# A change to a kernel

A Trainium2 kernel in raw Bass. Each change is traced through the code before it is run; then its result is given, and at the end why.

## The inputs

From the reference program:

~~~python
kernel_name = 'mk_seq_postln_d1_jaxref_r4_f4245a'
_drawn_inputs = setup_inputs
def setup_inputs(seed: int=0):
    np.random.seed(seed)
    _w = jnp.asarray
    def _L0_attn_setup():
        import jax, jax.numpy as jnp
        import numpy as np
        HIDDEN = 1024
        NUM_HEADS = 32
        HEAD_DIM = HIDDEN // NUM_HEADS
        B, S = (2, 256)
        def _alibi_slopes(n):
            start = 2.0 ** (-2.0 ** (-(np.log2(n) - 3)))
            return np.array([start ** (i + 1) for i in range(n)], dtype=np.float32)
        key = jax.random.key(seed)
        k1, k2, k3, k4 = jax.random.split(key, 4)
        hidden_states = jax.random.normal(k1, (B, S, HIDDEN), jnp.float32)
        Wq = jax.random.normal(k2, (HIDDEN, HIDDEN), jnp.float32) * 0.02
        Wkv = jax.random.normal(k3, (HIDDEN, 2 * HEAD_DIM), jnp.float32) * 0.02
        Wo = jax.random.normal(k4, (HIDDEN, HIDDEN), jnp.float32) * 0.02
        return {'hidden_states': hidden_states, 'Wq': Wq, 'Wkv': Wkv, 'Wo': Wo}
    _L0_attn_in = _L0_attn_setup()
    def _L0_ffn_setup():
        import jax, jax.numpy as jnp
        import numpy as np
        RANKS = (8, 16, 32, 64)
        TOPK = 1
        SCALING = 1.0 / 4
        key = jax.random.key(seed)
        ks = jax.random.split(key, 7)
        D_IN, D_OUT, MAX_R, N_RANKS = (1024, 1024, 64, len(RANKS))
        B_, S_ = (4, 512)
        return {'hidden_states': jax.random.normal(ks[0], (B_, S_, D_IN), jnp.float32), 'W': jax.random.normal(ks[1], (D_OUT, D_IN), jnp.float32) * 0.02, 'b': jax.random.normal(ks[2], (D_OUT,), jnp.float32) * 0.02, 'A': jax.random.normal(ks[3], (MAX_R, D_IN), jnp.float32) * 0.02, 'B': jnp.zeros((D_OUT, MAX_R), jnp.float32) + jax.random.normal(ks[4], (D_OUT, MAX_R), jnp.float32) * 0.02, 'gate_w': jax.random.normal(ks[5], (N_RANKS, D_IN), jnp.float32) * 0.02, 'gate_b': jax.random.normal(ks[6], (N_RANKS,), jnp.float32) * 0.02}
    _L0_ffn_in = _L0_ffn_setup()
    _d = {'L0_attn_hidden_states': _L0_attn_in['hidden_states'], 'L0_attn_Wq': _L0_attn_in['Wq'], 'L0_attn_Wkv': _L0_attn_in['Wkv'], 'L0_attn_Wo': _L0_attn_in['Wo'], 'L0_ffn_W': _L0_ffn_in['W'], 'L0_ffn_b': _L0_ffn_in['b'], 'L0_ffn_A': _L0_ffn_in['A'], 'L0_ffn_B': _L0_ffn_in['B'], 'L0_ffn_gate_w': _L0_ffn_in['gate_w'], 'L0_ffn_gate_b': _L0_ffn_in['gate_b']}
    _x0 = _d['L0_attn_hidden_states']
    _d['L0_attn_hidden_states'] = jax.random.normal(jax.random.fold_in(jax.random.key(seed), 1), (2, 2048, 1024), dtype=_x0.dtype)
    del _x0
    return _d
def setup_inputs(seed=0):
    import zlib
    import numpy as np
    out = dict(_drawn_inputs(seed))
    spreads = {}
    factors = {'L0_ffn_b': 3.406, 'L0_ffn_gate_b': 23.337}
    for name, (base, spread) in spreads.items():
        noise = np.random.default_rng([zlib.crc32(name.encode()), seed]).standard_normal(out[name].shape)
        drawn = base * np.exp(spread * noise) if base else spread * noise
        out[name] = jnp.asarray(drawn.astype(out[name].dtype))
    for name, factor in factors.items():
        out[name] = (out[name] * factor).astype(out[name].dtype)
    return out
~~~

## The kernel

This version passes the check below. Parts that the changes do not touch are left out, as marked.

~~~python
from contextlib import ExitStack
import numpy as np
import concourse.bass as bass
from concourse import mybir
ALU = mybir.AluOpType
ACT = mybir.ActivationFunctionType
AX = mybir.AxisListType
F32 = mybir.dt.float32
F32R = mybir.dt.float32r
BF16 = mybir.dt.bfloat16
I32 = mybir.dt.int32
P = 128
B, T, D = 2, 2048, 1024
NH, DH = 32, 32
DC = D // P
GH = P // DH
HG = NH // GH
QB = 512
NSEG = T // QB
QT = QB // P
SCALE = DH ** -0.5
EPS = 1e-5
MASKED = -1.0e30
START = 1
KR = 3 * DH + 1
RANKS = (8, 16, 32, 64)
NRK = len(RANKS)
RM = max(RANKS)
WX = D + RM + NRK
WCH = WX // 3
NTT = B * T // P
DIST0 = NSEG * QT - QT
def alibi_slopes(n):
    start = 2.0 ** (-2.0 ** (-(np.log2(n) - 3)))
    return [float(np.float32(start ** (i + 1))) for i in range(n)]
def ktiles(s):
    return QT * (s + 1)
TILES_B = HG * GH * sum(ktiles(s) for s in range(NSEG))
STEPS_B = TILES_B // GH
def tiles_before(s, u):
    return HG * GH * sum(ktiles(x) for x in range(s)) + u * (GH * ktiles(s))
def steps_before(s, u):
    return HG * sum(ktiles(x) for x in range(s)) + u * ktiles(s)
def parity(s, u0, n=3):
    return (HG * s + u0) % n
def parity_of(count):
    return count % 3
def a_chunks(s):
    return [(h, t, c, QB if c < s else (t + 1) * P) for c in range(s + 1) for h in range(GH) for t in range(QT)]
# ... lines 50 to 73 stand in the diff
        for h in range(GH):
            i = k * GH + h
# ... lines 76 to 86 stand in the diff
    nc.disable_value_cache = True
    slopes = alibi_slopes(NH)
    att = nc.dram_tensor("att_scratch", (B * NSEG * HG, QT, P, P), F32, kind="Internal").ap()
    slope_rows = nc.dram_tensor("slope_rows", (NH, QB), F32, kind="Internal").ap()
    xb = x.rearrange("b (s t p) d -> b s p t d", t=QT, p=P)
    xt = x.rearrange("b (i p) d -> (b i) p d", p=P)
    ot = out.rearrange("b (i p) d -> (b i) p d", p=P)
    wq_v = wq.rearrange("(c p) (g m) -> g p c m", p=P, m=P)
    wo_v = wo.rearrange("(c p) n -> c p n", p=P)
    w_v = w.rearrange("(o p) n -> o p n", p=P)
    with ExitStack() as ctx:
        def sem(name):
            return ctx.enter_context(nc.semaphore(name))
        def sb(c, name, shape, dt):
            return c.enter_context(nc.sbuf_tensor(name, shape, dt))
        def pb(c, name, shape, dt=F32):
            return c.enter_context(nc.psum_tensor(name, shape, dt))
        ident = sb(ctx, "ident", [P, P], F32)
        attention(nc, sb, pb, sem, slopes, xb, wq_v, wkv, att, slope_rows, ident)
        feed_forward(nc, sb, pb, sem, xt, ot, wo_v, w_v, bias, la, lb, gate_w, gate_b, att, ident)
def attention(nc, sb, pb, sem, slopes, xb, wq_v, wkv, att, slope_rows, ident):
    with ExitStack() as ctx:
        identb = sb(ctx, "identb", [P, P], BF16)
        maskb = sb(ctx, "maskb", [P, P], BF16)
# ... lines 111 to 116 stand in the diff
        slope_row = sb(ctx, "slope_row", [NH, QB], F32R)
        kpos_i = sb(ctx, "kpos_i", [P, T], I32)
        xs = sb(ctx, "xs", [P, QT, D], F32)
        xh = sb(ctx, "xh", [P, DC, QB], F32R)
        xl = sb(ctx, "xl", [P, DC, QB], F32R)
        wkv_raw = sb(ctx, "wkv_raw", [P, DC, 2 * DH], F32)
        wkvh = sb(ctx, "wkvh", [P, DC, P], F32R)
        wkvl = sb(ctx, "wkvl", [P, DC, P], F32R)
        wq_raw = sb(ctx, "wq_raw", [P, DC, P], F32)
        wqh = sb(ctx, "wqh", [P, DC, P], F32R)
        wql = sb(ctx, "wql", [P, DC, P], F32R)
        kmax = sb(ctx, "kmax", [P, T], F32R)
        kexp = sb(ctx, "kexp", [P, T], F32R)
# ... lines 130 to 137 stand in the diff
        shift_t = sb(ctx, "shift_t", [GH * QT, P], F32R)
        prob = [sb(ctx, f"prob{i}", [P, GH, QB], F32) for i in range(3)]
        o_sb = sb(ctx, "o_sb", [P, QB], F32)
        s_sb = sb(ctx, "s_sb", [P, QB], F32)
        r_sb = sb(ctx, "r_sb", [P, QB], F32)
        at_sb = sb(ctx, "at_sb", [P, QB], F32)
        ps_s = [pb(ctx, f"ps_s{i}", [P, QB]) for i in range(3)]
        ps_a = [pb(ctx, f"ps_a{i}", [P, QB]) for i in range(2)]
        ps_o = pb(ctx, "ps_o", [P, QB])
        ps_sum = pb(ctx, "ps_sum", [P, QB])
        ps_m = pb(ctx, "ps_m", [P, QB])
        counters = []
        def counter(name):
            counters.append(sem(name))
            return counters[-1]
        pool_c = sem("pool_c")
        vec_c = sem("vec_c")
# ... lines 155 to 159 left out
        wq_in = counter("wq_in")
# ... lines 161 to 164 left out
        kv_hi = counter("kv_hi")
        kv_lo = counter("kv_lo")
        kv_done = counter("kv_done")
        vt_ps = counter("vt_ps")
        vt_done = counter("vt_done")
        wqh_done = counter("wqh_done")
        wql_done = counter("wql_done")
# ... lines 172 to 178 stand in the diff
        c_out = counter("c_out")
        c_in = counter("c_in")
        o_copied = counter("o_copied")
        r_done = counter("r_done")
        at_done = counter("at_done")
        at_out = counter("at_out")
        s_full = counter("s_full")
        e_done = counter("e_done")
# ... lines 187 to 194 stand in the diff
                prologue(b)
                for s in range(NSEG):
                    more = s + 1 < NSEG
                    if s == 0:
                        for u in range(HG - 2):
                            unit_step(b, s, u, u, plan_step(s, True, s, True, False, u > 0))
                    else:
# ... lines 202 to 204 left out
                    unit_step(b, s, HG - 2, HG - 2, plan_step(s, True, s, more, more, True))
                    unit_step(b, s, HG - 1, HG - 1, plan_step(s, more, s + 1, more, False, True))
                epilogue(b)
        def ahead(s, u, d, const):
            return (s, u + d) if const + d < HG else (s + 1, const + d - HG)
        def unit_no(b, s, u):
            return b * UB + (HG * s) + u
        with nc.Block() as start:
            @start.sync
            def _(sp):
                for c in counters:
                    sp.sem_inc(c, START)
        block = ctx.enter_context(nc.Block())
# ... lines 218 to 224 stand in the diff
                return qst[buf][3 * DH:KR].bitcast(F32)
# ... lines 226 to 244 stand in the diff
            def store_before(g):
                sp.wait_ge(at_done, START + g)
                sp.dma_start(att[g - 1].rearrange("t p q -> p t q"),
                             at_sb[:].rearrange("p (t q) -> p t q", t=QT)).then_inc(at_out, 16)
# ... lines 249 to 276 stand in the diff
            nc.gpsimd.memset(ident[:], 0.0).then_inc(pool_c, 1)
            nc.gpsimd.memset(identb[:], 0.0).then_inc(pool_c, 1)
            nc.gpsimd.memset(maskb[:], 0.0).then_inc(pool_c, 1)
            nc.gpsimd.memset(maskt[:], 0.0).then_inc(pool_c, 1)
            nc.gpsimd.memset(ones[:], 1.0).then_inc(pool_c, 1)
            nc.gpsimd.iota(dist_i[:], [[P, DIST0 + QT]], base=-P * DIST0, channel_multiplier=1).then_inc(pool_c, 1)
            pool.wait_ge(pool_c, 6)
            nc.gpsimd.iota(kpos_i[3 * DH:KR], [[1, T]], base=0, channel_multiplier=0).then_inc(pool_c, 1)
            pool.wait_ge(pool_c, 7)
            for m in (ident, identb):
                nc.gpsimd.affine_select(out=m[:], in_=m[:], compare_op=ALU.not_equal, fill=1.0, base=0,
                                        pattern=[[-1, P]], channel_multiplier=1).then_inc(pool_c, 1)
            nc.gpsimd.affine_select(out=maskb[:], in_=maskb[:], compare_op=ALU.is_ge, fill=MASKED, base=0,
# ... lines 290 to 306 stand in the diff
            def split_x(b, s, j):
# ... lines 308 to 338 stand in the diff
                        slot = parity_of(steps_before(s, const) + k)
                        bank = parity_of(tiles_before(s, const) + GH * k + h)
                        act.wait_ge(s_full, START + b * TILES_B + tiles_before(s, u) + GH * k + h + 1)
                        if h == 0:
                            early = s == 0 and const == 0 and k < 3
                            act.wait_ge(pv_done, START + b * STEPS_B + (0 if early else steps_before(s, u) + k - 2))
                        nc.scalar.activation(prob[slot][:, h, c0:], ps_s[bank][:, c0:], ACT.Exp,
                                             bias=alibi_of(u, h, k - QT * s)).then_inc(e_done, 1)
                    if what == "OE":
                        act.wait_ge(pv_done, START + b * STEPS_B + steps_before(s, u) + ktiles(s))
                        act.wait_ge(at_done, START + g)
                        nc.scalar.activation(o_sb[:], ps_o[:], ACT.Copy).then_inc(o_copied, 1)
                        nc.scalar.activation(s_sb[:], ps_sum[:], ACT.Copy).then_inc(o_copied, 1)
            def alibi_of(u, h, dist_tiles):
# ... lines 353 to 358 stand in the diff
            for h in range(NH):
                nc.vector.memset(slope[:, h:h + 1], slopes[h]).then_inc(vec_c, 1)
            nc.vector.memset(kexp[3 * DH:KR].bitcast(F32), 1.0).then_inc(vec_c, 1)
            dve.wait_ge(pool_c, 7)
# ... lines 363 to 368 stand in the diff
            for t in range(QT):
                nc.vector.tensor_copy(slope_row[:, t * P:(t + 1) * P], ps_m[0:NH, 0:P]).then_inc(vec_c, 1)
            dve.wait_ge(wkv_in, 16)
# ... lines 372 to 378 stand in the diff
                                        ALU.subtract).then_inc(vec_c, 1)
            nc.vector.tensor_tensor(wkvl[:, :, 3 * DH:P], wkv_raw[:, :, DH:2 * DH],
                                    wkvh[:, :, 3 * DH:P].bitcast(F32), ALU.subtract).then_inc(vec_c, 1)
            def split_x(b, s, j):
                n = DC * (b * NSEG + s) + j
                dve.wait_ge(xh_done, START + n + 1)
                nc.vector.tensor_tensor(xl[:, j], ps_m[:], xh[:, j].bitcast(F32), ALU.subtract).then_inc(xl_done, 1)
            def take_kv(b, s):
                sg = b * NSEG + s
                cols = slice(s * QB, (s + 1) * QB)
                dve.wait_ge(kv_ps, START + sg + 1)
                if s == 0:
                    dve.wait_ge(pv_done, START + b * STEPS_B)
                nc.vector.tensor_copy(kexp[0:3 * DH, cols], ps_m[0:3 * DH]).then_inc(kv_hi, 1)
                nc.vector.tensor_copy(vt_sb[3 * DH:P], ps_m[3 * DH:P]).then_inc(kv_hi, 1)
                dve.wait_ge(kv_hi, START + 2 * (sg + 1))
                nc.vector.tensor_tensor(kexp[DH:2 * DH, cols], ps_m[DH:2 * DH], kexp[DH:2 * DH, cols].bitcast(F32),
                                        ALU.subtract).then_inc(kv_lo, 1)
                dve.wait_ge(kv_lo, START + sg + 1)
                nc.vector.tensor_copy(kmax[0:3 * DH, cols], kexp[0:3 * DH, cols].bitcast(F32)).then_inc(kv_done, 1)
            def take_v(b, s):
                sg = b * NSEG + s
# ... lines 401 to 412 stand in the diff
                nc.vector.tensor_reduce(mxp[:, h * QT + t, c:c + 1], ps_a[i % 2][:, 0:cols], AX.X,
                                        ALU.max).then_inc(a_done, 1)
            def shifts(b, s, u):
                g = unit_no(b, s, u)
# ... lines 417 to 431 stand in the diff
                    dve.wait_ge(o_copied, START + 2 * g)
                    nc.vector.reciprocal(r_sb[:, cols], s_sb[:, cols]).then_inc(r_done, 1)
                else:
                    dve.wait_ge(r_done, START + QT * g)
                    dve.wait_ge(at_out, START + 16 * (g - 1))
                    nc.vector.tensor_tensor(at_sb[:], o_sb[:], r_sb[:], ALU.mult).then_inc(at_done, 1)
            def prologue(b):
                for j in range(DC):
                    split_x(b, 0, j)
# ... lines 441 to 447 stand in the diff
            def step(b, s, u, const, plan):
                i = 0
                for what, arg in plan:
                    if what == "X":
                        split_x(b, s + 1, arg)
                    if what == "KV":
                        take_kv(b, s + 1)
# ... lines 455 to 461 stand in the diff
                    if what == "C":
                        shifts(b, *ahead(s, u, 1, const))
                    if what == "R":
                        divide(unit_no(b, s, u), arg)
            def epilogue(b):
                for part in range(QT + 1):
                    divide(b * UB + UB, part)
            walk(dve, prologue, step, epilogue)
        @block.tensor
        def _(pe):
            pe.wait_ge(pool_c, 11)
            pe.wait_ge(vec_c, NH)
            nc.tensor.transpose(ps_m[0:NH, 0:P], slope[:], ident[:]).then_inc(pe_c, 1)
            pe.wait_ge(vec_c, VEC_C)
            def turn_x(b, s, j, g):
# ... lines 477 to 482 left out
                for t in range(QT):
                    last = nc.tensor.transpose(ps_m[:, t * P:(t + 1) * P], xs[:, t, j * P:(j + 1) * P], ident[:])
                last.then_inc(xt_ps, 1)
            def three(ps, wh, wl, mh, ml, start, stop):
                nc.tensor.matmul(ps, wh, mh, start=start, stop=False)
                nc.tensor.matmul(ps, wh, ml, start=False, stop=False)
                return nc.tensor.matmul(ps, wl, mh, start=False, stop=stop)
            def project_kv(b, s):
# ... lines 491 to 493 left out
                for j in range(DC):
                    last = three(ps_m[:], wkvh[:, j], wkvl[:, j], xh[:, j], xl[:, j], j == 0, j == DC - 1)
                last.then_inc(kv_ps, 1)
            def turn_v(b, s):
# ... lines 498 to 500 left out
                for t in range(QT):
                    last = nc.tensor.transpose(ps_m[:, t * DH:(t + 1) * DH], vt_sb[3 * DH:P, t * P:(t + 1) * P],
                                               ident[3 * DH:P, 3 * DH:P])
                last.then_inc(vt_ps, 1)
            def project_q(b, s, u, j):
                g = unit_no(b, s, u)
                if j == 0:
                    pe.wait_ge(wqh_done, START + g + 1)
                    pe.wait_ge(wql_done, START + g + 1)
                last = three(ps_m[:], wqh[:, j], wql[:, j], xh[:, j], xl[:, j], j == 0, j == DC - 1)
                if j == DC - 1:
                    last.then_inc(q_ps, 1)
            def scores_for_max(b, s, u, i, chunk, buf):
# ... lines 514 to 520 stand in the diff
                last = nc.tensor.matmul(ps[:, 0:cols], qst[buf][0:KR, h, t * P:(t + 1) * P],
                                        kmax[0:KR, c * QB:c * QB + cols], start=True, stop=c < s)
                if c == s:
# ... lines 524 to 530 stand in the diff
                    turn_x(b, 0, j, b * UB)
                project_kv(b, 0)
                turn_v(b, 0)
                for u in range(2):
# ... lines 535 to 546 stand in the diff
                buf = parity(s, const)
                i = 0
                for what, arg in plan:
                    if what == "X":
                        turn_x(b, s + 1, arg, g + 1)
                    if what == "KV":
                        project_kv(b, s + 1)
                    if what == "VT":
                        turn_v(b, s + 1)
                    if what == "Q":
                        if arg == 0 and ("VT", 0) in plan:
                            pe.wait_ge(vt_done, START + b * NSEG + s + 2)
                        elif arg == 0:
                            pe.wait_ge(c_out, START + g + 1)
                        project_q(b, *ahead(s, u, 2, const), arg)
                    if what == "A":
                        scores_for_max(b, *ahead(s, u, 1, const), i, arg, parity(s, const + 1))
# ... lines 564 to 570 stand in the diff
                    if what == "S":
                        k, h = arg
                        c0 = max(0, k - QT * s) * P
                        bank = parity_of(tiles_before(s, const) + GH * k + h)
                        if arg == (0, 0):
                            pe.wait_ge(c_in, START + 16 * (g + 1))
                        early = s == 0 and const == 0 and GH * k + h < 3
                        pe.wait_ge(e_done, START + b * TILES_B + (0 if early else tiles_before(s, u) + GH * k + h - 2))
                        diagonal = k >= QT * s
                        last = nc.tensor.matmul(ps_s[bank][:, c0:], kexp[0:KR, k * P:(k + 1) * P],
                                                qst[buf][0:KR, h, c0:], start=True, stop=not diagonal)
                        if diagonal:
# ... lines 583 to 602 stand in the diff
        woh = sb(ctx, "woh", [P, DC, D], F32R)
        wol = sb(ctx, "wol", [P, DC, D], F32R)
        wth = sb(ctx, "wth", [P, DC, WX], F32R)
        wtl = sb(ctx, "wtl", [P, DC, WX], F32R)
        bth = sb(ctx, "bth", [RM, D], F32R)
        btl = sb(ctx, "btl", [RM, D], F32R)
# ... lines 609 to 613 left out
        at_raw = sb(ctx, "at_raw", [P, HG, P], F32)
        ath = [sb(ctx, f"ath{i}", [P, HG, P], F32R) for i in range(2)]
        atl = [sb(ctx, f"atl{i}", [P, HG, P], F32R) for i in range(2)]
# ... lines 617 to 642 left out
        def counter(name):
            counters.append(sem(name))
            return counters[-1]
# ... lines 646 to 689 left out
        def turned(ps):
            return ps[:].rearrange("p a (k r) -> p (a k) r", r=P)
# ... lines 692 to 701 left out
        def _(sp):
# ... lines 703 to 725 left out
            att_tiles = att.rearrange("(a g) t p q -> a t p g q", g=HG)
# ... lines 727 to 741 left out
        def _(pool):
            nc.gpsimd.iota(col_i[:], [[1, RM]], base=-RANKS[0], channel_multiplier=0).then_inc(f_c, 1)
            for r in range(NRK - 1):
                nc.gpsimd.memset(rank_step[:, r:r + 1], float(RANKS[r + 1] - RANKS[r])).then_inc(f_c, 1)
# ... lines 746 to 753 left out
        def _(act):
            for c in range(RAW):
                if c < DC:
                    act.wait_ge(raw_in[c % 2], 16 * (c // 2 + 1))
                    nc.scalar.activation(woh[:, c], z_sb[c % 2][:], ACT.Copy).then_inc(raw_hi, 1)
                else:
                    act.wait_ge(raw_ps, c - DC + 1)
                    src = turned(ps_t if c % 2 else ps_y)
                    if c < 2 * DC:
                        o = c - DC
                        nc.scalar.activation(wth[:, :, o * P:(o + 1) * P], src, ACT.Copy).then_inc(raw_hi, 1)
                    elif c == 2 * DC:
                        nc.scalar.activation(wth[:, :, D:WX], src[:, :, 0:RM + NRK], ACT.Copy).then_inc(raw_hi, 1)
                    else:
                        nc.scalar.activation(bth[:].rearrange("r (o p) -> r o p", p=P), src[0:RM],
                                             ACT.Copy).then_inc(raw_hi, 1)
            def split_at(n, par):
                act.wait_ge(at_in, START + 16 * (n + 1))
                if_used_wait(act, n, par)
                nc.scalar.activation(ath[par][:], at_raw[:], ACT.Copy).then_inc(ath_done, 1)
# ... lines 774 to 780 left out
            def step(n, a, j, has_next, has_after):
                act.wait_ge(t_ps, START + n + 1)
                nc.scalar.activation(hth[:], turned(ps_t), ACT.Copy).then_inc(hth_done, 1)
# ... lines 784 to 786 left out
                nc.scalar.activation(tth[:], ps_l[0:RM, 0:P], ACT.Copy).then_inc(tth_done, 1)
# ... lines 788 to 792 left out
        def _(dve):
            for c in range(RAW):
                dve.wait_ge(raw_hi, c + 1)
                src = turned(ps_t if c % 2 else ps_y)
                if c < DC:
                    nc.vector.tensor_tensor(wol[:, c], z_sb[c % 2][:], woh[:, c].bitcast(F32),
                                            ALU.subtract).then_inc(raw_lo, 1)
                elif c < 2 * DC:
                    cols = slice((c - DC) * P, (c - DC + 1) * P)
                    nc.vector.tensor_tensor(wtl[:, :, cols], src, wth[:, :, cols].bitcast(F32),
                                            ALU.subtract).then_inc(raw_lo, 1)
                elif c == 2 * DC:
                    nc.vector.tensor_tensor(wtl[:, :, D:WX], src[:, :, 0:RM + NRK], wth[:, :, D:WX].bitcast(F32),
                                            ALU.subtract).then_inc(raw_lo, 1)
                else:
                    nc.vector.tensor_tensor(btl[:].rearrange("r (o p) -> r o p", p=P), src[0:RM],
                                            bth[:].rearrange("r (o p) -> r o p", p=P).bitcast(F32),
                                            ALU.subtract).then_inc(raw_lo, 1)
# ... lines 811 to 814 left out
            def split_at(n, par):
                dve.wait_ge(ath_done, START + n + 1)
                if_used_wait(dve, n, par)
                nc.vector.tensor_tensor(atl[par][:], at_raw[:], ath[par][:].bitcast(F32),
                                        ALU.subtract).then_inc(atl_done, 1)
            def norm(i, n, src, dst, done):
                s = ln[i]
                for k in range(2):
                    nc.vector.bn_stats(stat[i][:, k], src[:, k * 512:(k + 1) * 512]).then_inc(s["stat"], 1)
# ... lines 824 to 831 left out
                nc.vector.tensor_tensor(sq[i][:], inv[i][:], inv[i][:], ALU.mult).then_inc(s["sq"], 1)
                dve.wait_ge(s["sq"], START + n + 1)
                nc.vector.scalar_tensor_tensor(half[i][:], sq[i][:], -0.5, var[i][:], ALU.mult,
                                               ALU.mult).then_inc(s["half"], 1)
                dve.wait_ge(s["half"], START + n + 1)
                nc.vector.scalar_tensor_tensor(rstd[i][:], half[i][:], 1.5, inv[i][:], ALU.add,
                                               ALU.mult).then_inc(s["rstd"], 1)
                dve.wait_ge(s["rstd"], START + n + 1)
                nc.vector.tensor_scalar(dst, src, mv[i][:, 0:1], rstd[i][:, 0:1], ALU.subtract,
                                        ALU.mult).then_inc(done, 1)
# ... lines 842 to 850 left out
            def choose(n):
# ... lines 852 to 859 left out
                nc.vector.scalar_tensor_tensor(taken[:], gate[:, 0:NRK - 1], gate[:, NRK - 1:NRK], rank_step[:],
                                               ALU.is_lt, ALU.mult, accum_out=width[:]).then_inc(g_vec, 1)
                dve.wait_ge(g_vec, START + (NRK + 1) * (n + 1))
                nc.vector.scalar_tensor_tensor(t_sb[:], col[:], width[:, 0:1],
                                               ps_z[:, NZ - 1, last_piece:last_piece + RM],
                                               ALU.is_lt, ALU.mult).then_inc(t_done, 1)
                dve.wait_ge(tth_done, START + n + 1)
                nc.vector.tensor_tensor(ttl[:], ps_l[0:RM, 0:P], tth[:].bitcast(F32),
                                        ALU.subtract).then_inc(ttl_done, 1)
# ... lines 869 to 885 left out
            def step(n, a, j, has_next, has_after):
                dve.wait_ge(hth_done, START + n + 1)
                nc.vector.tensor_tensor(htl[:], turned(ps_t), hth[:].bitcast(F32), ALU.subtract).then_inc(htl_done, 1)
# ... lines 889 to 896 left out
        def _(pe):
            for c in range(DC, RAW):
                pe.wait_ge(raw_in[c % 2], 16 * (c // 2 + (2 if c == 2 * DC else 1)))
                pe.wait_ge(raw_lo, c - 1)
                raw, ps = z_sb[c % 2], ps_t if c % 2 else ps_y
                for k in range(DC):
                    dst = ps[:, k // QT, (k % QT) * P:(k % QT + 1) * P]
                    if c < 2 * DC:
                        last = nc.tensor.transpose(dst, raw[:, k * P:(k + 1) * P], ident[:])
                    elif c == 2 * DC:
                        last = nc.tensor.transpose(dst[:, 0:RM + NRK], raw[0:RM + NRK, k * P:(k + 1) * P],
                                                   ident[0:RM + NRK, 0:RM + NRK])
                    else:
                        last = nc.tensor.transpose(dst[0:RM], raw[:, k * RM:(k + 1) * RM], ident[:])
                last.then_inc(raw_ps, 1)
            pe.wait_ge(raw_lo, RAW)
            def first_product(n, par):
# ... lines 914 to 916 left out
                for half_no in range(2):
                    cols = slice(half_no * 512, (half_no + 1) * 512)
                    ps = ps_y[:, half_no]
                    for c in range(HG):
                        first, end = c == 0, c == HG - 1
                        nc.tensor.matmul(ps, ath[par][:, c], woh[:, c, cols], start=first, stop=False)
                        nc.tensor.matmul(ps, ath[par][:, c], wol[:, c, cols], start=False, stop=False)
                        last = nc.tensor.matmul(ps, atl[par][:, c], woh[:, c, cols], start=False, stop=end)
                last.then_inc(y_ps, 1)
            def second_product(n, p):
                ps = ps_z[:, p, 0:WCH]
                for c in range(DC):
                    nc.tensor.matmul(ps, hth[:, c], wth[:, c, piece(p)], start=c == 0, stop=False,
                                     skip_group_check=True)
                    nc.tensor.matmul(ps, hth[:, c], wtl[:, c, piece(p)], start=False, stop=False,
                                     skip_group_check=True)
                    last = nc.tensor.matmul(ps, htl[:, c], wth[:, c, piece(p)], start=False, stop=False,
                                            skip_group_check=True)
                return last
            def step(n, a, j, has_next, has_after):
                pe.wait_ge(h_done, START + n + 1)
                pe.wait_ge(htl_done, START + n)
                for k in range(DC):
                    last = nc.tensor.transpose(ps_t[:, k // QT, (k % QT) * P:(k % QT + 1) * P],
                                               h_sb[:, k * P:(k + 1) * P], ident[:])
                last.then_inc(t_ps, 1)
# ... lines 943 to 956 left out
                for p in range(NZ):
                    cols = slice(p * WCH, min(D, (p + 1) * WCH))
                    ps = ps_z[:, p, 0:cols.stop - cols.start]
                    nc.tensor.matmul(ps, tth[:], bth[:, cols], start=False, stop=False, skip_group_check=True)
                    nc.tensor.matmul(ps, tth[:], btl[:, cols], start=False, stop=False, skip_group_check=True)
                    last = nc.tensor.matmul(ps, ttl[:], bth[:, cols], start=False, stop=True,
                                            skip_group_check=True)
                last.then_inc(z_ps, 1)
# ... lines 965 to 967 left out
def kernel(**inputs):
# ... lines 969 to 972 left out
    for name in _INS:
        a = np.ascontiguousarray(inputs[name])
        arrays[f"in_{name}"] = a
        args.append(nc.dram_tensor(f"in_{name}", a.shape, mybir.dt.from_np(a.dtype), kind="ExternalInput").ap())
    out = nc.dram_tensor("out", (B, T, D), F32, kind="ExternalOutput").ap()
# ... lines 978 to 980 left out
~~~

## The check

Each version is built for the chip and then run in the instruction-level simulator with its race detector on. The run must end, and the outputs must be finite and agree with the reference within bounds. A version can fail by a data race, a semaphore race, a deadlock, NaN or inf, wrong values, a read of memory that it has not written, or a refusal by the build. The simulator fills memory that was never written with NaN and refuses most reads of bytes that still belong to an earlier tile. The race detector takes semaphore waits and drains, with what follows from them, as order. Queue order serves between TensorE's matmuls and transposes, except in the row-tile case below; on another engine it does not order a compute instruction's write after an earlier compute instruction's read, whatever the distance. It also counts as data races, when nothing orders them, two engines on one PSUM bank and 32-partition quadrant, reads included; two matmuls from different row tiles of one tiling mode into one bank and quadrant; and two Pool instructions in which different Q7 cores both read or both write the same 16 partitions, the cores being counted from each operand's start partition. A wait on an engine's compute instruction covers its earlier compute instructions. Most reads of SBUF or PSUM bytes last written under another tensor's name are refused, padding included.

## Change 1, to the kernel above

~~~diff
--- before.py
+++ after.py
@@ -50,24 +50,18 @@
 def plan_step(s, has_a, sa, has_q, prep, has_r):
     n = ktiles(s)
     slots = n * GH
-    last = slots - GH
     chunks = a_chunks(sa) if has_a else []
-    items = []
-    if prep:
-        items += [("X", j) for j in range(DC)] + [("KV", 0), ("VT", 0)]
-    pieces = DC
-    q_items = [("WS", 0)] + [("Q", j) for j in range(pieces)] + [("QE", 0)] if has_q else []
+    a_slots = slots - 6
     at = {}
-    first = 1
-    for i, x in enumerate(items):
-        at.setdefault(first + i * max(1, (last // 2) // max(1, len(items))) if items else 0, []).append(x)
-    q0 = max(at) + 1 if at else min(5, last // 2)
-    for i, x in enumerate(q_items):
-        at.setdefault(min(last - 1, q0 + i), []).append(x)
     for i, x in enumerate(chunks):
-        at.setdefault(min(last - 1, 1 + i * (last - 2) // len(chunks)), []).insert(0, ("A", x))
+        at.setdefault(i * a_slots // len(chunks), []).append(("A", x))
     if has_a:
-        at.setdefault(last, []).append(("C", 0))
+        at.setdefault(a_slots, []).append(("C", 0))
+    misc = [("X", j) for j in range(DC)] + [("KV", 0), ("VT", 0)] if prep else []
+    if has_q:
+        misc += [("Q", j) for j in range(DC)] + [("QE", 0), ("WS", 0)]
+    for i, x in enumerate(misc):
+        at.setdefault(min(a_slots - 1, 1 + i), []).append(x)
     out = []
     recip_at = {2: 0, 4: 1, 6: 2, 8: 3, 9: 4}
     for k in range(n):
@@ -76,11 +70,10 @@
             out.append(("S", (k, h)))
             if has_r and i in recip_at:
                 out.append(("R", recip_at[i]))
-            here = at.get(i, [])
-            out += [x for x in reversed(here) if x[0] == "A"] + [x for x in here if x[0] != "A"]
-        if k:
-            out.append(("PV", k - 1))
-    out.append(("PV", n - 1))
+            out += at.get(i, [])
+            if k and h % 2:
+                out.append(("PV" if h == 1 else "SM", k - 1))
+    out += [("PV", n - 1), ("SM", n - 1)]
     out.append(("OE", 0))
     return out
 def program(nc, x, wq, wkv, wo, w, bias, la, lb, gate_w, gate_b, out):
@@ -111,6 +104,7 @@
         maskt = sb(ctx, "maskt", [P, P], BF16)
         ones = sb(ctx, "ones", [P, DH], F32)
         slope = sb(ctx, "slope", [P, NH], F32)
+        slope4 = sb(ctx, "slope4", [P, NH, QT], F32)
         dist_i = sb(ctx, "dist_i", [P, DIST0 + QT], I32)
         dist = sb(ctx, "dist", [P, DIST0 + QT], F32)
         alibi = sb(ctx, "alibi", [P, NH, DIST0 + QT], F32)
@@ -130,8 +124,6 @@
         vt_sb = sb(ctx, "vt_sb", [P, QB], F32)
         val = sb(ctx, "val", [P, T // P, DH], F32)
         qst = [sb(ctx, f"qst{i}", [P, GH, QB], F32R) for i in range(3)]
-        qh = sb(ctx, "qh", [P, QB], F32R)
-        ql = sb(ctx, "ql", [P, QB], F32R)
         mxp = sb(ctx, "mxp", [P, GH * QT, NSEG], F32)
         mx = sb(ctx, "mx", [P, GH * QT], F32)
         shift = sb(ctx, "shift", [P, GH * QT], F32)
@@ -172,7 +164,8 @@
         q_ps = counter("q_ps")
         qh_done = counter("qh_done")
         ql_done = counter("ql_done")
-        q_in = counter("q_in")
+        slope_in = counter("slope_in")
+        again_in = counter("again_in")
         c_max = counter("c_max")
         c_vec = counter("c_vec")
         c_ps = counter("c_ps")
@@ -187,8 +180,7 @@
         a_full = counter("a_full")
         a_done = counter("a_done")
         pv_done = counter("pv_done")
-        QDMA = 3 * GH + 1
-        VEC_C = 2 * NH + 3 + QT + 8
+        VEC_C = 2 * NH + 3 + 2 * QT + 8
         UB = NSEG * HG
         def walk(eng, prologue, unit_step, epilogue):
             with eng.Fori(0, B) as b:
@@ -218,7 +210,7 @@
         @block.sync
         def _(sp):
             sp.dma_start(wkv_raw[:], wkv.rearrange("(c p) m -> p c m", p=P)).then_inc(wkv_in, 16)
-            sp.wait_ge(vec_c, 2 * NH + 3 + QT)
+            sp.wait_ge(vec_c, 2 * NH + 3 + 2 * QT)
             sp.dma_start(slope_rows, slope_row[:].bitcast(F32)).then_inc(rows_out, 16)
             sp.wait_ge(rows_out, 16)
             def last_row(buf):
@@ -226,19 +218,19 @@
             def load_x(b, s):
                 sp.wait_ge(xt_ps, START + DC * (b * NSEG + s))
                 sp.dma_start(xs[:], xb[b, s]).then_inc(x_in, 16)
-            def load_wq(b, s, u):
-                sp.wait_ge(wql_done, START + unit_no(b, s, u))
+            def load_wq(number, u):
+                sp.wait_ge(wql_done, START + number)
                 sp.dma_start(wq_raw[:], wq_v[u]).then_inc(wq_in, 16)
-            def stack_q(b, s, u, buf, old_tiles):
+            def put_slopes(b, s, u, buf, old_tiles):
                 g = unit_no(b, s, u)
                 sp.wait_ge(s_full, START + old_tiles)
-                sp.wait_ge(qh_done, START + g + 1)
-                sp.wait_ge(ql_done, START + g + 1)
-                sp.dma_start(last_row(buf), slope_rows[bass.ds(u * GH, GH)].rearrange("(a h) t -> a h t", a=1)).then_inc(q_in, 16)
-                for h in range(GH):
-                    for row, src in ((0, qh), (1, qh), (2, ql)):
-                        sp.dma_start(qst[buf][row * DH:(row + 1) * DH, h].bitcast(F32),
-                                     src[h * DH:(h + 1) * DH].bitcast(F32)).then_inc(q_in, 16)
+                sp.wait_ge(slope_in, START + 16 * g)
+                sp.dma_start(last_row(buf), slope_rows[bass.ds(u * GH, GH)].rearrange("(a h) t -> a h t", a=1)).then_inc(slope_in, 16)
+            def repeat_q(b, s, u, buf):
+                g = unit_no(b, s, u)
+                sp.wait_ge(qh_done, START + GH * (g + 1))
+                sp.wait_ge(again_in, START + 16 * g)
+                sp.dma_start(qst[buf][DH:2 * DH].bitcast(F32), qst[buf][0:DH].bitcast(F32)).then_inc(again_in, 16)
             def put_shift(b, s, u, buf):
                 sp.wait_ge(c_out, START + unit_no(b, s, u) + 1)
                 sp.dma_start(last_row(buf), shift_t[:].bitcast(F32)).then_inc(c_in, 16)
@@ -249,28 +241,33 @@
             def prologue(b):
                 load_x(b, 0)
                 for u in range(2):
-                    load_wq(b, 0, u)
-                    stack_q(b, 0, u, u, b * TILES_B)
+                    put_slopes(b, 0, u, u, b * TILES_B)
+                    load_wq(b * UB + u + 1, u + 1)
+                    repeat_q(b, 0, u, u)
                 put_shift(b, 0, 0, 0)
             def step(b, s, u, const, plan):
                 if ("QE", 0) in plan:
-                    load_wq(b, *ahead(s, u, 2, const))
+                    s2, u2 = ahead(s, u, 2, const)
+                    old = b * TILES_B + tiles_before(s, u)
+                    put_slopes(b, s2, u2, parity(s, const + 2), old)
+                    load_wq(unit_no(b, s, u) + 3, (u + 3) % HG)
                 if s == 0 and const == 0:
                     load_x(b, 1)
                 if const == HG - 1 and s + 2 < NSEG:
                     load_x(b, s + 2)
                 for what, arg in plan:
-                    if what == "R" and arg == 4:
+                    if what == "R" and arg == QT:
                         store_before(unit_no(b, s, u))
                     if what == "QE":
-                        s2, u2 = ahead(s, u, 2, const)
-                        stack_q(b, s2, u2, parity(s, const + 2), b * TILES_B + tiles_before(s, u))
+                        repeat_q(b, s2, u2, parity(s, const + 2))
                     if what == "C":
                         s1, u1 = ahead(s, u, 1, const)
                         put_shift(b, s1, u1, parity(s, const + 1))
             def epilogue(b):
                 store_before(b * UB + UB)
+            sp.dma_start(wq_raw[:], wq_v[0]).then_inc(wq_in, 16)
             walk(sp, prologue, step, epilogue)
+            sp.wait_ge(wq_in, START + 16 * (B * UB + 1))
             sp.wait_ge(at_out, START + 16 * B * UB)
         @block.gpsimd
         def _(pool):
@@ -290,17 +287,17 @@
                                     pattern=[[-1, P]], channel_multiplier=1).then_inc(pool_c, 1)
             nc.gpsimd.affine_select(out=maskt[:], in_=maskt[:], compare_op=ALU.is_ge, fill=MASKED, base=0,
                                     pattern=[[1, P]], channel_multiplier=-1).then_inc(pool_c, 1)
-            def split_wq(b, s, u):
-                g = unit_no(b, s, u)
-                pool.wait_ge(wqh_done, START + g + 1)
+            def split_wq(number):
+                pool.wait_ge(wqh_done, START + number + 1)
                 nc.gpsimd.tensor_tensor(wql[:], wq_raw[:], wqh[:].bitcast(F32), ALU.subtract).then_inc(wql_done, 1)
             def prologue(b):
                 for u in range(2):
-                    split_wq(b, 0, u)
+                    split_wq(b * UB + u + 1)
             def step(b, s, u, const, plan):
                 for what, arg in plan:
                     if what == "WS":
-                        split_wq(b, *ahead(s, u, 2, const))
+                        split_wq(unit_no(b, s, u) + 3)
+            split_wq(0)
             walk(pool, prologue, step, lambda b: None)
         @block.scalar
         def _(act):
@@ -308,31 +305,31 @@
                 n = DC * (b * NSEG + s) + j
                 act.wait_ge(xt_ps, START + n + 1)
                 nc.scalar.activation(xh[:, j], ps_m[:], ACT.Copy).then_inc(xh_done, 1)
-            def split_wq(b, s, u):
-                g = unit_no(b, s, u)
-                act.wait_ge(wq_in, START + 16 * (g + 1))
-                act.wait_ge(q_ps, START + g)
+            def split_wq(number):
+                act.wait_ge(wq_in, START + 16 * (number + 1))
+                act.wait_ge(q_ps, START + number)
                 nc.scalar.activation(wqh[:], wq_raw[:], ACT.Copy).then_inc(wqh_done, 1)
-            def take_q(b, s, u):
-                g = unit_no(b, s, u)
-                act.wait_ge(q_ps, START + g + 1)
-                act.wait_ge(q_in, START + 16 * QDMA * g)
-                nc.scalar.activation(qh[:], ps_m[:], ACT.Copy, scale=SCALE).then_inc(qh_done, 1)
+            def take_q(b, s, u, buf, old_tiles):
+                act.wait_ge(q_ps, START + unit_no(b, s, u) + 1)
+                act.wait_ge(s_full, START + old_tiles)
+                for h in range(GH):
+                    nc.scalar.activation(qst[buf][0:DH, h], ps_m[h * DH:(h + 1) * DH], ACT.Copy,
+                                         scale=SCALE).then_inc(qh_done, 1)
             def prologue(b):
                 for j in range(DC):
                     split_x(b, 0, j)
                 for u in range(2):
-                    split_wq(b, 0, u)
-                    take_q(b, 0, u)
+                    take_q(b, 0, u, u, b * TILES_B)
+                    split_wq(b * UB + u + 1)
             def step(b, s, u, const, plan):
                 g = unit_no(b, s, u)
                 for what, arg in plan:
                     if what == "X":
                         split_x(b, s + 1, arg)
                     if what == "WS":
-                        split_wq(b, *ahead(s, u, 2, const))
+                        split_wq(g + 3)
                     if what == "QE":
-                        take_q(b, *ahead(s, u, 2, const))
+                        take_q(b, *ahead(s, u, 2, const), parity(s, const + 2), b * TILES_B + tiles_before(s, u))
                     if what == "S":
                         k, h = arg
                         c0 = max(0, k - QT * s) * P
@@ -353,6 +350,7 @@
                 return alibi_c[:, bass.ds((u * GH + h) * (DIST0 + QT) + DIST0 + dist_tiles, 1)]
             alibi_c = alibi[:].rearrange("p h j -> p (h j)")
             act.wait_ge(vec_c, VEC_C)
+            split_wq(0)
             walk(act, prologue, step, lambda b: None)
         @block.vector
         def _(dve):
@@ -363,6 +361,9 @@
             nc.vector.tensor_copy(dist[:], dist_i[:]).then_inc(vec_c, 1)
             nc.vector.tensor_copy(kmax[3 * DH:KR], kpos_i[3 * DH:KR]).then_inc(vec_c, 1)
             dve.wait_ge(vec_c, NH + 3)
+            slope4_c = slope4[:].rearrange("p h t -> p (h t)")
+            for t in range(QT):
+                nc.vector.tensor_copy(slope4[:, :, t], slope[:]).then_inc(vec_c, 1)
             for h in range(NH):
                 nc.vector.tensor_scalar(alibi[:, h], dist[:], slopes[h], None, ALU.mult).then_inc(vec_c, 1)
             dve.wait_ge(pe_c, 1)
@@ -372,7 +373,7 @@
             for r in range(3):
                 nc.vector.tensor_copy(wkvh[:, :, r * DH:(r + 1) * DH], wkv_raw[:, :, 0:DH]).then_inc(vec_c, 1)
             nc.vector.tensor_copy(wkvh[:, :, 3 * DH:P], wkv_raw[:, :, DH:2 * DH]).then_inc(vec_c, 1)
-            dve.wait_ge(vec_c, 2 * NH + 3 + QT + 4)
+            dve.wait_ge(vec_c, 2 * NH + 3 + 2 * QT + 4)
             for r in range(3):
                 cols = slice(r * DH, (r + 1) * DH)
                 nc.vector.tensor_tensor(wkvl[:, :, cols], wkv_raw[:, :, 0:DH], wkvh[:, :, cols].bitcast(F32),
@@ -401,12 +402,13 @@
                 dve.wait_ge(vt_ps, START + sg + 1)
                 nc.vector.tensor_copy(val[:, s * QT:(s + 1) * QT], ps_m[:, 0:QT * DH].rearrange(
                     "p (t d) -> p t d", t=QT)).then_inc(vt_done, 1)
-            def take_q(b, s, u):
+            def take_q(b, s, u, buf):
                 g = unit_no(b, s, u)
-                dve.wait_ge(qh_done, START + g + 1)
-                dve.wait_ge(q_in, START + 16 * QDMA * g)
-                nc.vector.scalar_tensor_tensor(ql[:], ps_m[:], SCALE, qh[:].bitcast(F32), ALU.mult,
-                                               ALU.subtract).then_inc(ql_done, 1)
+                for h in range(GH):
+                    dve.wait_ge(qh_done, START + GH * g + h + 1)
+                    nc.vector.scalar_tensor_tensor(qst[buf][2 * DH:3 * DH, h], ps_m[h * DH:(h + 1) * DH], SCALE,
+                                                   qst[buf][0:DH, h].bitcast(F32), ALU.mult,
+                                                   ALU.subtract).then_inc(ql_done, 1)
             def maximum(b, s, u, i, chunk):
                 h, t, c, cols = chunk
                 dve.wait_ge(a_full, START + b * TILES_B + tiles_before(s, u) + i + 1)
@@ -417,15 +419,11 @@
                 dve.wait_ge(a_done, START + b * TILES_B + tiles_before(s, u) + GH * ktiles(s))
                 nc.vector.tensor_reduce(mx[:], mxp[:, :, 0:s + 1], AX.X, ALU.max).then_inc(c_max, 1)
                 dve.wait_ge(c_max, START + g + 1)
-                for h in range(GH):
-                    nc.vector.scalar_tensor_tensor(
-                        shift[:, h * QT:(h + 1) * QT], slope_four(u, h), float(QB * s), mx[:, h * QT:(h + 1) * QT],
-                        ALU.mult, ALU.subtract).then_inc(c_vec, 1)
+                nc.vector.scalar_tensor_tensor(shift[:], slope4_c[:, bass.ds(u * (GH * QT), GH * QT)], float(QB * s),
+                                               mx[:], ALU.mult, ALU.subtract).then_inc(c_vec, 1)
                 dve.wait_ge(c_ps, START + g + 1)
                 dve.wait_ge(c_in, START + 16 * g)
                 nc.vector.tensor_copy(shift_t[:], ps_m[0:GH * QT, 0:P]).then_inc(c_out, 1)
-            def slope_four(u, h):
-                return slope[:, bass.ds(u * GH + h, 1)].to_broadcast([P, QT])
             def divide(g, part):
                 if part < QT:
                     cols = slice(part * P, (part + 1) * P)
@@ -441,7 +439,7 @@
                 take_kv(b, 0)
                 take_v(b, 0)
                 for u in range(2):
-                    take_q(b, 0, u)
+                    take_q(b, 0, u, u)
                 for i, chunk in enumerate(a_chunks(0)):
                     maximum(b, 0, 0, i, chunk)
                 shifts(b, 0, 0)
@@ -455,7 +453,7 @@
                     if what == "VT":
                         take_v(b, s + 1)
                     if what == "QE":
-                        take_q(b, *ahead(s, u, 2, const))
+                        take_q(b, *ahead(s, u, 2, const), parity(s, const + 2))
                     if what == "A":
                         maximum(b, *ahead(s, u, 1, const), i, arg)
                         i += 1
@@ -514,7 +512,10 @@
                 h, t, c, cols = chunk
                 ps = ps_a[i % 2]
                 if i == 0:
-                    pe.wait_ge(q_in, START + 16 * QDMA * (unit_no(b, s, u) + 1))
+                    g = unit_no(b, s, u)
+                    pe.wait_ge(slope_in, START + 16 * (g + 1))
+                    pe.wait_ge(again_in, START + 16 * (g + 1))
+                    pe.wait_ge(ql_done, START + GH * (g + 1))
                     pe.wait_ge(kv_done, START + b * NSEG + s + 1)
                 early = isinstance(u, int) and s == 0 and u == 0 and i < 2
                 pe.wait_ge(a_done, START + b * TILES_B + (0 if early else tiles_before(s, u) + i - 1))
@@ -524,7 +525,7 @@
                     last = nc.tensor.matmul(ps[:, cols - P:cols], identb[:], maskb[:], start=False, stop=True)
                 last.then_inc(a_full, 1)
             def turn_shift(b, s, u):
-                pe.wait_ge(c_vec, START + GH * (unit_no(b, s, u) + 1))
+                pe.wait_ge(c_vec, START + unit_no(b, s, u) + 1)
                 nc.tensor.transpose(ps_m[0:GH * QT, 0:P], shift[:], ident[:]).then_inc(c_ps, 1)
             def prologue(b):
                 for j in range(DC):
@@ -535,12 +536,12 @@
                     if u == 0:
                         pe.wait_ge(vt_done, START + b * NSEG + 1)
                     else:
-                        pe.wait_ge(ql_done, START + b * UB + 1)
+                        pe.wait_ge(ql_done, START + GH * (b * UB + 1))
                     for j in range(DC):
                         project_q(b, 0, u, j)
                 for i, chunk in enumerate(a_chunks(0)):
                     scores_for_max(b, 0, 0, i, chunk, 0)
-                pe.wait_ge(ql_done, START + b * UB + 2)
+                pe.wait_ge(ql_done, START + GH * (b * UB + 2))
                 turn_shift(b, 0, 0)
             def step(b, s, u, const, plan):
                 g = unit_no(b, s, u)
@@ -564,7 +565,7 @@
                         i += 1
                     if what == "C":
                         if ("QE", 0) in plan:
-                            pe.wait_ge(ql_done, START + g + 3)
+                            pe.wait_ge(ql_done, START + GH * (g + 3))
                         else:
                             pe.wait_ge(c_out, START + g + 1)
                         turn_shift(b, *ahead(s, u, 1, const))
@@ -583,20 +584,20 @@
                             last = nc.tensor.matmul(ps_s[bank][:, c0:c0 + P], identb[:], maskt[:], start=False,
                                                     stop=True)
                         last.then_inc(s_full, 1)
-                    if what == "PV":
+                    if what in ("PV", "SM"):
                         k = arg
                         c0 = max(0, k - QT * s) * P
                         slot = parity_of(steps_before(s, const) + k)
                         pe.wait_ge(e_done, START + b * TILES_B + tiles_before(s, u) + GH * (k + 1))
-                        if k == 0:
+                        if k == 0 and what == "PV":
                             pe.wait_ge(vt_done, START + b * NSEG + s + 1)
                             pe.wait_ge(o_copied, START + 2 * g)
-                        for ps, weights in ((ps_o, val[:, k]), (ps_sum, ones[:])):
-                            for h in range(GH):
-                                last = nc.tensor.matmul(ps[h * DH:(h + 1) * DH, c0:], weights,
-                                                        prob[slot][:, h, c0:], start=k == 0,
-                                                        stop=k == ktiles(s) - 1)
-                        last.then_inc(pv_done, 1)
+                        ps, weights = (ps_o, val[:, k]) if what == "PV" else (ps_sum, ones[:])
+                        for h in range(GH):
+                            last = nc.tensor.matmul(ps[h * DH:(h + 1) * DH, c0:], weights, prob[slot][:, h, c0:],
+                                                    start=k == 0, stop=k == ktiles(s) - 1)
+                        if what == "SM":
+                            last.then_inc(pv_done, 1)
             walk(pe, prologue, step, lambda b: None)
 def feed_forward(nc, sb, pb, sem, xt, ot, wo_v, w_v, bias, la, lb, gate_w, gate_b, att, ident):
     with ExitStack() as ctx:
~~~

### Trace

1. The hunks in order.
- `plan_step`: new slots for A, C, X, KV, VT, Q, QE, WS; PV is split into PV (`ps_o`) and SM (`ps_sum`).
- SBUF: `slope4` added, `qh` and `ql` removed.
- Semaphores: `q_in` is replaced by `slope_in` and `again_in`; `QDMA` goes; `VEC_C` grows by QT.
- SP: `load_wq(number, u)`, `put_slopes`, `repeat_q`, an initial load of `wq_raw`, a final wait on `wq_in`.
- Pool and ACT: `split_wq(number)` runs one unit further ahead; ACT `take_q` writes `qst` directly.
- DVE: `slope4` copies, `take_q` per head, one shift instruction instead of four.
- PE: waits on `slope_in`, `again_in`, GH-scaled `ql_done`, unit-scaled `c_vec`; PV and SM apart, `pv_done` on SM.

2. Plan for s=0: n=4, slots=16, a_slots=10. With sa=0, sixteen chunks sit at `i * 10 // 16`, slots 0 to 9, in ascending i; C is at 10. Without prep, Q0..Q7 fall at 1..8 and QE and WS at 9. With prep, 20 items: X0..X7 at 1..8, KV at 9, and VT, Q0..Q7, QE, WS also at 9, in list order. For s=3, a_slots=58, QE is at 9 and WS at 10. QE always precedes C. Every engine walks the same list, so a cycle needs a wait on a later item.

3. `vec_c`: NH memsets, then 3, then QT `slope4` copies, NH alibi, QT `slope_row` copies: 2·32+3+8=75 before `wkvh`. SP waits for `2 * NH + 3 + 2 * QT`=75, DVE for 79, and VEC_C=83 after four `wkvl`. All agree. `slope4` reads `slope` after `dve.wait_ge(vec_c, NH + 3)`, and the wait for 79 completes it before any shift. Growth is 512 bytes against 4096 freed.

4. Does the merged shift keep its layout? `slope4_c` places head H, tile t at 4H+t. `bass.ds(u * 16, 16)` covers heads 4u..4u+3 with four copies each, matching `shift` column `h * QT + t` and `mx`. `c_vec` rises once per unit and PE waits `START + unit_no + 1`. The next write of `mx` and `shift` follows `dve.wait_ge(c_ps, ...)`. Closed.

5. Weight pipeline. Numbers: 0 before the walk; b·32+1 and b·32+2 in the prologue; then g+3 for the 30 steps that have QE, local units 0..29. The last of batch 0 is 32, and batch 1 continues at 33 and 34. Loads follow the same numbers, giving B·UB+1=65, as the final `wq_in` wait expects. The group is number mod 8: step u=5 loads `(5 + 3) % HG`=0, and g=29 (u=5) loads group 0 for batch 1. Prologue loads are groups 1 and 2, after group 0 is held.

6. Can a load overwrite `wq_raw` early? `sp.wait_ge(wql_done, START + number)` needs splits 0..number-1; each Pool split waited on its ACT split. Can a split overwrite `wqh` early? `act.wait_ge(q_ps, START + number)` needs projections 0..number-1; Pool inherits that through `wqh_done`. PE unit g waits `wqh_done` and `wql_done` at START+g+1, i.e. split g. In step g the SP waits for splits up to g+2, last made in step g-1 or the prologue. In the prologue, load 1 needs only split 0, and ACT makes split 1 after `take_q` of unit 0; PE then projects unit 1. No cycle appears.

7. For s>0 the unit may be a register, so `(u + 3) % HG` is then a modulo in a register expression. The loop is in lines left out, and the Trainium skill does not say how such an expression is built. This remains a small unknown, and no refusal follows from a printed line.

8. Query buffers: unit g+2 uses the buffer of g-1. Put with `old = tiles_before(s, u)`, both `put_slopes` and ACT `take_q` wait until all S of units before g are done. S(g-1) is the last reader. DVE follows through `qh_done`, and `repeat_q` follows `put_slopes` in SP and waits `qh_done` at GH·(unit+1). The DMA's earlier read of rows 0:32 was confirmed by `again_in` at PE before that unit's A, thus before its S. In batch 1, `b * TILES_B` covers all readers. No WAR race is left.

9. Row contents: rows 0:32 are q high, 32:64 a DMA copy, 64:96 q low, row 96 the slope. `kexp` holds k high, k low, k high, so the products match the old ones. The new copy is a plain one in rows of one tensor; its dim 0 carries the partitions on both sides. Before A of a unit, PE waits `slope_in` 16(g+1), `again_in` 16(g+1) and `ql_done` 4(g+1), so every row of KR is written. The shift DMA over row 96 waits `c_out`, which follows `c_max` and the maxima of A, so A's reads are over. S waits `c_in`.

10. Operand legality in `take_q`: ACT reads 32 partitions of `ps_m` at 32h and writes SBUF at 0. DVE reads one PSUM tensor at 32h and one SBUF tensor at 0, writing at 64. It has a single PSUM input, as the Trainium skill's "PSUM — Partial Sum Buffer" requires, and starts are on quadrants. Two SBUF inputs in different quadrants do not occur.

11. Do ACT and DVE collide on `ps_m`? ACT may be reading head h+1 or later while DVE reads head h, since `dve.wait_ge(qh_done, START + GH * g + h + 1)` puts ACT past h. The same skill page lets different quadrants of one bank be accessed together. Their `qst` bytes are also disjoint by head.

12. Other `ps_m` users. C waits `ql_done` 4(g+3), meaning both engines have finished unit g+2's q. Next Q waits `c_out` g+1, or `vt_done` after VT. Project unit 1 in the prologue waits `ql_done` 4(b·32+1). The entry waits of `turn_x` and of the KV and VT helpers are left out. `turn_x` receives g+1 unscaled in a step, and its preceding `ps_m` use there is the shift transpose; which semaphore it takes cannot be read.

13. PV and SM: PV(k-1) comes after S(k,1), SM(k-1) after S(k,3). Both need `e_done` 4k, and exp(k-1,3) is earlier in ACT's list. SM(0) lacks the `o_copied` wait, yet PV(0) executed `pe.wait_ge(o_copied, START + 2 * g)` earlier on PE, and that count includes both copies. Exp at k waits for `pv_done` k-2, i.e. SM(k-3), the last reader of its slot of three; the matching PV precedes it on PE. For k=0 of a later unit, steps_before-2 gives step N-3 likewise. OE waits for the last SM. Start and stop flags per head quadrant and bank are as before.

14. SP order in a step: slopes, weight load, x load, then at slot 9 the store, `repeat_q`, later the shift. The store waits `at_done` g, produced by R part 4, which precedes the slot-9 items on DVE and depends on OE of the previous unit. `repeat_q` waits ACT's QE. `put_slopes` waits for `slope_in` 16g, `repeat_q` for `again_in` 16g, so neither semaphore has two DMAs in flight, which the Trainium skill's "DMA: Bandwidth & Descriptors" warns about. No wait points forward.

15. Weighing: no certain fault was found. The riskiest new access is ACT's direct write of `qst` rows 0:32 in a buffer three units old, closed by `act.wait_ge(s_full, START + old_tiles)`. Remaining doubt lies in the register modulo and the unseen entry waits. The forecast is that the version passes.

Verdict before the run: it passes the check (chance of passing: 84 in 100).

### Result

The version passed the check.

## Why change 1 passed

A near version failed with a semaphore race:

~~~text
SemaphoreRace: SP (I-180) increments semaphore 123:again_in from 17 to 33 and is not ordered after PE (I-73965)'s wait for it >= 17, which can be met by SP (I-149) (incremented it to 17) and also by this update: on hardware the wait may pass after either.
~~~

From that version to this one:

~~~diff
--- before.py
+++ after.py
@@ -228,5 +228,7 @@
                 sp.dma_start(last_row(buf), slope_rows[bass.ds(u * GH, GH)].rearrange("(a h) t -> a h t", a=1)).then_inc(slope_in, 16)
             def repeat_q(b, s, u, buf):
-                sp.wait_ge(qh_done, START + GH * (unit_no(b, s, u) + 1))
+                g = unit_no(b, s, u)
+                sp.wait_ge(qh_done, START + GH * (g + 1))
+                sp.wait_ge(again_in, START + 16 * g)
                 sp.dma_start(qst[buf][DH:2 * DH].bitcast(F32), qst[buf][0:DH].bitcast(F32)).then_inc(again_in, 16)
             def put_shift(b, s, u, buf):
~~~

The easiest place to break is `again_in`, raised by every `repeat_q`. The PE prologue projects both units 0 and 1 before `scores_for_max` of unit 0 waits `pe.wait_ge(again_in, START + 16 * (g + 1))`, which is 17. `qh_done` for unit 1 can therefore be reached, and the second copy issued, while the first copy is in flight and before PE's wait has passed.

In the passing version, `sp.wait_ge(again_in, START + 16 * g)` holds that second copy until the count is 17, so only the first copy can satisfy PE's wait.

The near version waits only on `qh_done`. Its message shows the result: the SP update from 17 to 33 is not ordered after PE's wait for 17, which either update can meet. The two SP instructions are likely the prologue copies of units 0 and 1, judging by the values.

The deciding rule is in the message: a wait must not be satisfiable by different unordered increments. The Trainium skill's "DMA: Bandwidth & Descriptors" gives the chip's reason: engine completions of a later DMA can fill the count of an earlier one. On a chip, PE could then read rows 32:64 of `qst` before they land (not run).

The trace in hindsight. The forecast was right. Step 14 decided it: `again_in` 16g leaves no two copies in flight, which the near version confirms. One detail there is false: "at slot 9 the store, `repeat_q`". The store is at slot 9, but in prep steps with s=1 or s=2 QE is the 19th of the 20 items (index 18), so it falls at slot 19. The order is unharmed. Step 15 named the direct ACT write as the riskiest place, while the near failure was in the semaphore of step 14. Step 7 left the register modulo open and step 12 the unseen entry waits; the pass settles both for the build and the checker.

To carry over. When a change gives several DMAs one completion semaphore, check that each DMA that a wait does not count is ordered after that wait or after the completions that it counts, especially where a prologue issues two before the consumer's first wait.
